# A change to a kernel

A Trainium2 kernel in raw Bass. Each change is traced through the code before it is run; then its result is given, and at the end why.

## The inputs

From the reference program:

~~~python
kernel_name = 'mk_seq_postln_d1_jaxref_r8_17b564'
~~~

The reference program's inputs, by name, type and shape:

~~~text
L0_attn_x: float32 [16, 512, 128]
L0_attn_Wz: float32 [128, 256]
L0_attn_Win: float32 [128, 648]
L0_attn_Wzg: float32 [256, 512]
L0_attn_Wout: float32 [512, 128]
L0_attn_dt_bias: float32 [8]
L0_attn_A_log: float32 [8]
L0_attn_D_param: float32 [8]
L0_ffn_P_w: float32 [64, 128]
L0_ffn_U1: float32 [12, 64]
L0_ffn_U2: float32 [12, 64]
L0_ffn_U3: float32 [12, 64]
L0_ffn_W1: float32 [12, 512, 128]
L0_ffn_W2: float32 [12, 128, 512]
L0_ffn_b2: float32 [12, 128]
~~~

## The kernel

This version passes the check below. Parts that the changes do not touch are left out, as marked.

~~~python
from contextlib import ExitStack
import numpy as np
import concourse.bass as bass
from concourse import mybir
F32 = mybir.dt.float32
F32R = mybir.dt.float32r
I32 = mybir.dt.int32
U32 = mybir.dt.uint32
ALU = mybir.AluOpType
ACT = mybir.ActivationFunctionType
AX = mybir.AxisListType
P = 128
D = 128
NB, T = 16, 512
NC = T // P
H, HD, NS = 8, 64, 64
NQ = H // 2
DI = H * HD
DZ = 2 * D
NK = DZ // P
E, TOPK = 12, 3
HID = 512
NH = HID // P
NG = E * D // T
EG = E // NG
NR = 3
B2ROW = 32
DTROW = 64
LOROW = 32
LN_EPS = 1e-5
MIX_USES = (
    [("xT", "xT", 1), ("dtB", "dt_raw", 1), ("BC", "BC", 1)]
    + [(f"z{k}", "silu", k + 1) for k in range(NK)]
    + [(f"X{c}", "Xd", c + 1) for c in range(NC)]
    + [(f"zg{q}", "zg", q + 1) for q in range(NQ)]
    + [("G", "Gm", 1), ("cum", "cumexp", 1), ("ends", "ends", 1)]
    + [(f"st{c}", "state", c + 1) for c in range(NC - 1)]
    + [("seg0", "segexp", 1)]
    + [u for q in range(NQ) for u in (
        (f"decb{q}", "decb", q + 1), (f"inter{q}", "inter", q + 1), (f"XT{q}", "skip", q + 1),
        (f"seg{2 * q + 1}", "segexp", 2 * q + 2), (f"seg{2 * q + 2}", "segexp", 2 * q + 3), (f"intra{q}", "y", q + 1))
       if u[0] != f"seg{2 * NQ}"]
    + [("out", "v", 1)]
)
MIX_USE = {u[0]: n for n, u in enumerate(MIX_USES)}
NX = 3
class Batch:
    def __init__(self, reg, off):
        self.reg, self.off = reg, off
    def prev(self):
        return Batch(self.reg, self.off - 1)
    def index(self):
        if self.reg is None:
            return self.off
        return self.reg + self.off if self.off else self.reg
class Product:
    def __init__(self, sem, name, n, step=1):
        self.sem, self.name, self.n, self.step = sem, name, n, step
        self.done = 0
def layer_program(nc, x, Wz, Win, Wzg, Wout, dt_bias, A_log, D_param, P_w, U1T, U2T, U3T, W1T, W2T, b2, out):
    ctx = ExitStack()
    with ctx:
        def sb(name, shape, dt=F32):
            return ctx.enter_context(nc.sbuf_tensor(name, shape, dt))
        w1_hi, w1_lo = sb("w1_hi", [P, E, HID], F32R), sb("w1_lo", [P, E, HID], F32R)
        w2_hi, w2_lo = sb("w2_hi", [P, NH, E * D], F32R), sb("w2_lo", [P, NH, E * D], F32R)
        wbc_hi, wbc_lo = sb("wbc_hi", [P, 2 * NS], F32R), sb("wbc_lo", [P, 2 * NS], F32R)
        wz_hi, wz_lo = sb("wz_hi", [P, DZ], F32R), sb("wz_lo", [P, DZ], F32R)
        wx_hi, wx_lo = sb("wx_hi", [P, DI], F32R), sb("wx_lo", [P, DI], F32R)
        wzg_hi, wzg_lo = sb("wzg_hi", [P, NK, DI], F32R), sb("wzg_lo", [P, NK, DI], F32R)
        wbdt = sb("wbdt", [P, P])
        wout = sb("wout", [P, NQ, D])
        router = sb("router", [P, P])
        b2_sb = sb("b2_sb", [NS, D])
        ident, upper = sb("ident", [P, P]), sb("upper", [P, P])
        strict_r = sb("strict_r", [P, P], F32R)
        pick_f, pick = sb("pick_f", [P, E]), sb("pick", [P, E], F32R)
        pairs = sb("pairs", [P, DI], F32R)
        iota_i, iota_e = sb("iota_i", [P, E], I32), sb("iota_e", [P, E])
        bias_b, neg_a, d_col = sb("bias_b", [P, H]), sb("neg_a", [P, H]), sb("d_col", [P, NQ])
        x_in = sb("x_in", [P, NC, D])
        xT = sb("xT", [P, T])
        xT_hi, xT_lo = sb("xT_hi", [P, T], F32R), sb("xT_lo", [P, T], F32R)
        BT, CT = sb("BT", [NS, T]), sb("CT", [NS, T])
        B_tok = sb("B_tok", [P, NC, NS])
        Xd = sb("Xd", [P, NC, DI])
        Ua_hi, Ua_lo = sb("Ua_hi", [P, T], F32R), sb("Ua_lo", [P, T], F32R)
        Gm = sb("Gm", [P, NC, P])
        Wt = sb("Wt", [P, 2, 2 * T])
        S = sb("S", [NS, NC - 1, DI])
        pw, ut = S[:, 0, 0:D], S[:, 0, D:2 * D]
        decb = sb("decb", [P, T])
        yt = sb("yt", [P, T])
        zg = sb("zg", [P, NQ, T])
        dt_s = sb("dt_s", [P, 6, NC * H])
        delta, a = sb("delta", [P, NC, H]), sb("a", [P, NC, H])
        a_hi, a_lo = sb("a_hi", [P, NC, H], F32R), sb("a_lo", [P, NC, H], F32R)
        ends = sb("ends", [P, (NC - 1) * H])
        total = sb("total", [NS, NC * H])
        silu = Wt[:, 0, :].rearrange("p (k t) -> p k t", k=NK)
        pairs_f = Wt[:, 1, 0:DI]
        strict = Wt[:, 0, 0:P]
        Xde = Wt[:, :, :].rearrange("p a b -> p (a b)")[:, 0:(NC - 1) * DI].rearrange("p (c n) -> p c n", c=NC - 1)
        rows = sb("rows", [P, T])
        rows_s = sb("rows_s", [P, T], F32R)
        fbuf = sb("fbuf", [P, 4, T])
        x1 = fbuf[:, 0, :].rearrange("p (c d) -> p c d", c=NC)
        x1T = fbuf[:, 1, :]
        acc = sb("acc", [P, NC, D])
        acc_odd = sb("acc_odd", [P, D])
        wide = [fbuf[:, 2, :], fbuf[:, 3, :]]
        sp_hi, sp_lo = sb("sp_hi", [P, NH, T], F32R), sb("sp_lo", [P, NH, T], F32R)
        lg = fbuf[:, 3, 0:NC * NR * E].rearrange("p (g e) -> p g e", e=E)
        mx = fbuf[:, 3, NC * NR * E:NC * NR * (E + 8)].rearrange("p (g e) -> p g e", e=8)
        ix = sb("ix", [P, NC * NR, 8], U32)
        hot = fbuf[:, 2, 0:TOPK * NC * NR * E].rearrange("p (k g e) -> p k g e", k=TOPK, g=NC * NR)
        ssum, srec = sb("ssum", [P, NC * NR]), sb("srec", [P, NC * NR])
        dw2_new, dw2 = sb("dw2_new", [P, NC, E]), sb("dw2", [P, NC, E])
        dwpad = sb("dwpad", [P, NC, DTROW])
        st6, mv, nrm = sb("st6", [P, NC, 6]), sb("mv", [P, NC, 2]), sb("nrm", [P, 6, NC])
        xb = [ctx.enter_context(nc.psum_tensor(f"mix_bank{n}", [P, T], F32)) for n in range(NX)]
        hb = [ctx.enter_context(nc.psum_tensor(f"exp_bank{n}", [P, T], F32)) for n in range(NH)]
        rb = ctx.enter_context(nc.psum_tensor("row_bank", [P, T], F32))
        prods = {}
        def product(name, n, step=1):
            prods[name] = Product(ctx.enter_context(nc.semaphore(name)), name, n, step)
        for name, n in dict(
            ps_xT=1, xT=1, xT_lo=1, ps_dtB=1, dt_raw=1, dt_v=15, dt_s=2, dt_q=1, a_split=1, ps_BC=1, BC=1,
            ps_z=NK, tanh=NK, silu=NK, silu_hi=NK, silu_lo=NK, ps_X=NC, Xd=NC, ps_zg=NQ, zg=NQ,
            ps_G=1, Gm=1, ps_cum=1, cumexp=1, cum_hi=1, cum_lo=1, ps_ends=1, ends=1, Xde=NC - 1,
            ps_st=NC - 1, state=NC - 1, st_tmp=NC - 2, ps_decb=NQ, decb=NQ, Ua=2 * NQ, Ua_lo=2 * NQ, ps_seg=2 * NQ, segexp=2 * NQ,
            W=2 * NQ, ps_inter=NQ, inter=NQ, ps_XT=NQ, skip=NQ, ps_intra=NQ, y=NQ, gated=NQ, ps_out=1, v=1,
            ln1_v=7, ln1_s=2, x1=1, ps_x1T=1, x1T=1, ps_lg=1, lg=1, rt_v=8, rt_s=1, dw=1, ps_dwT=1, dwT=1, dw_hi=1,
            dw_lo=1, ps_row=E, xw=E, xw_hi=E, xw_lo=E, ps_h=E - 1, ps_h_full=NH, gelu=NH, gelu_hi=NH, gelu_lo=NH // 2, gelu_lo_v=NH // 2, ps_b2=1, acc=1,
            ps_y=NC * NG, comb=NC * (E + 1), ln2_v=7, ln2_s=2, o=1,
        ).items():
            product(name, n)
        product("x_in", 1, 16)
        product("stored", 1, 16)
        sems = {n: ctx.enter_context(nc.semaphore("set_" + n)) for n in
                ("mix_w", "win", "wbdt", "small", "decay_par", "ring0", "ring1", "ring2", "ring3", "w_hi", "w_lo0", "w_lo1", "masks", "cast", "chain", "alog", "ps_r", "router", "pad")}
        waited = {}
        def wait(eng, name, b, k=None):
            p = prods[name]
            v = b.off * p.n * p.step + (p.n if k is None else k) * p.step
            seen = waited.setdefault(id(eng), {})
            if (b.reg is None and v <= 0) or seen.get(name, -10**9) >= v:
                return
            seen[name] = v
            eng.wait_ge(p.sem, v if b.reg is None else b.reg * (p.n * p.step) + v)
        def alone(eng):
            eng.nop(nofuse=True)
        def sig(name, ins):
            p = prods[name]
            p.done += 1
            ins.then_inc(p.sem, p.step)
        def link(eng, name, b, ins, count):
            count[0] += 1
            sig(name, ins)
            wait(eng, name, b, count[0])
        def mm3(ps, pairs, start=True, stop=True, before=lambda j: None):
            last = None
            n = len(pairs)
            for j, (s_hi, s_lo, m_hi, m_lo) in enumerate(pairs):
                before(j)
                nc.tensor.matmul(ps, s_hi, m_hi, start=start and j == 0, stop=False)
                nc.tensor.matmul(ps, s_hi, m_lo, start=False, stop=False)
                last = nc.tensor.matmul(ps, s_lo, m_hi, start=False, stop=stop and j == n - 1)
            return last
        def mix_bank(b, use):
            n = MIX_USE[use]
            if n >= NX:
                before, owner = n - NX, b
            else:
                before, owner = max(m for m in range(len(MIX_USES)) if m % NX == n), b.prev()
            _, reader, k = MIX_USES[before]
            wait(nc.tensor, reader, owner, k)
            return xb[n % NX]
        def bank_of(use):
            return xb[MIX_USE[use] % NX]
        tok = lambda c: slice(c * P, (c + 1) * P)
        PE, DVE, AC, PO, SP = nc.tensor, nc.vector, nc.scalar, nc.gpsimd, nc.sync
        NW = 2 * E
        RING = 4
# ... lines 185 to 187 left out
        def w_tile(k):
            if k < E:
                return W1T[:, k, :], w1_hi[:, k, :], w1_lo[:, k, :]
            kc, g = divmod(k - E, NG)
            cols = slice(g * T, (g + 1) * T)
            return W2T[kc * P:(kc + 1) * P, cols], w2_hi[:, kc, cols], w2_lo[:, kc, cols]
        def setup(eng):
            if eng is SP:
# ... lines 196 to 201 left out
                for k in range(NW):
                    if k == RING:
                        for j in range(2):
                            SP.dma_start(d_col[j * HD:(j + 1) * HD, :],
                                         D_param.rearrange("(q j) -> j q", j=2)[j, :].partition_broadcast(HD),
                                         allow_slow_non_contiguous=True).then_inc(sems["small"], 16)
                        SP.dma_start(wout[:, :, :], Wout.rearrange("(q p) n -> p q n", p=P)).then_inc(sems["small"], 16)
                        SP.dma_start(pw, P_w[:, :]).then_inc(sems["small"], 16)
                        SP.wait_ge(sems["pad"], 2)
                        for r, u in enumerate((U1T, U2T, U3T)):
                            SP.dma_start(ut[:, r * E:(r + 1) * E], u[:, :]).then_inc(sems["small"], 16)
                        SP.dma_start(b2_sb[B2ROW:B2ROW + E, :], b2[:, :]).then_inc(sems["small"], 16)
                    if k >= RING:
# ... lines 215 to 218 left out
            if eng is PO:
                PO.memset(wbdt[:, :], 0.0).then_inc(sems["pad"], 1)
                PO.memset(ut, 0.0).then_inc(sems["pad"], 1)
                for m, v in ((ident[:, :], 0.0), (upper[:, :], 1.0), (strict, 1.0)):
                    PO.memset(m, v).then_inc(sems["masks"], 1)
                PO.memset(pick_f[:, :], 0.0).then_inc(sems["masks"], 1)
                PO.memset(pairs_f, 0.0).then_inc(sems["masks"], 1)
                PO.memset(dwpad[:, :, :], 0.0).then_inc(sems["masks"], 1)
                PO.memset(decb[:, 0:P], 0.0).then_inc(sems["masks"], 1)
                PO.iota(iota_i[:, :], pattern=[[1, E]], base=0, channel_multiplier=0).then_inc(sems["masks"], 1)
                PO.wait_ge(sems["masks"], 8)
# ... lines 230 to 237 left out
                PO.affine_select(out=pairs_f, in_=pairs_f, compare_op=ALU.not_equal, fill=1.0, base=-DTROW,
                                 pattern=[[-1, H], [0, HD]], channel_multiplier=1).then_inc(sems["masks"], 1)
                PO.wait_ge(sems["masks"], 13)
                PO.affine_select(out=pick_f[:, :], in_=pick_f[:, :], compare_op=ALU.not_equal, fill=1.0, base=-LOROW,
                                 pattern=[[-1, E]], channel_multiplier=1).then_inc(sems["masks"], 1)
                PO.affine_select(out=pairs_f, in_=pairs_f, compare_op=ALU.not_equal, fill=1.0, base=-DTROW - LOROW,
                                 pattern=[[-1, H], [0, HD]], channel_multiplier=1).then_inc(sems["masks"], 1)
                PO.wait_ge(sems["decay_par"], 32)
                PO.wait_ge(sems["chain"], 4)
            if eng is DVE:
                DVE.wait_ge(sems["win"], 16)
                DVE.wait_ge(sems["pad"], 1)
                DVE.tensor_copy(wbdt[:, 0:NS], st_win[:, 0:NS]).then_inc(sems["wbdt"], 1)
                DVE.tensor_copy(wbdt[:, NS:NS + H], st_win[:, 2 * NS:2 * NS + H]).then_inc(sems["wbdt"], 1)
                win_parts = ((st_win[:, 0:2 * NS], wbc_hi[:, :], wbc_lo[:, :]), (st_win[:, 2 * NS + H:], wx_hi[:, :], wx_lo[:, :]))
                z_parts = ((st_wz, wz_hi[:, :], wz_lo[:, :]), (st_wzg, wzg_hi[:, :, :], wzg_lo[:, :, :]))
                for n, parts in enumerate((win_parts, z_parts)):
                    if n == 1:
                        DVE.wait_ge(sems["mix_w"], 32)
                        DVE.tensor_scalar(st_wzg, st_wzg, 0.5, None, ALU.mult).then_inc(sems["chain"], 1)
                        DVE.wait_ge(sems["chain"], 2)
                    for src, hi, _ in parts:
# ... lines 260 to 266 left out
                DVE.tensor_copy(pick[:, :], pick_f[:, :]).then_inc(sems["cast"], 1)
                DVE.tensor_copy(pairs[:, :], pairs_f).then_inc(sems["cast"], 1)
                DVE.tensor_copy(iota_e[:, :], iota_i[:, :]).then_inc(sems["cast"], 1)
                for c in range(NC):
                    DVE.tensor_copy(rows_s[:, tok(c)], decb[:, 0:P]).then_inc(sems["cast"], 1)
                DVE.wait_ge(sems["cast"], 8 + NC)
            if eng is PE:
                PE.wait_ge(sems["masks"], 15)
        def neg_a_ready(eng):
            if eng is AC:
                AC.wait_ge(sems["decay_par"], 32)
                AC.activation(neg_a[:, :], neg_a[:, :], ACT.Exp).then_inc(sems["alog"], 1)
            if eng is DVE:
                DVE.wait_ge(sems["alog"], 1)
                DVE.tensor_scalar(neg_a[:, :], neg_a[:, :], -1.0, None, ALU.mult).then_inc(sems["chain"], 1)
        def router_product(eng):
            if eng is PE:
                PE.wait_ge(sems["small"], 16 * 8)
                PE.wait_ge(sems["pad"], 2)
                PE.matmul(rb[:, 0:P], pw, ut, start=True, stop=True).then_inc(sems["ps_r"], 1)
            if eng is DVE:
                DVE.wait_ge(sems["ps_r"], 1)
                DVE.tensor_copy(router[:, :], rb[:, 0:P]).then_inc(sems["router"], 1)
        def split_expert_weights(eng, ks):
            for k in ks:
                _, hi, lo = w_tile(k)
                if eng is AC:
                    AC.wait_ge(sems[f"ring{k % RING}"], 16 * (k // RING + 1))
                    AC.copy(hi, fbuf[:, k % RING, :]).then_inc(sems["w_hi"], 1)
                if eng is (PO, DVE)[k % 2]:
                    eng.wait_ge(sems["w_hi"], k + 1)
                    eng.tensor_tensor(lo, fbuf[:, k % RING, :], hi.bitcast(F32), ALU.subtract).then_inc(sems[f"w_lo{k % 2}"], 1)
        def expert_weights_ready(eng):
            if eng in (PE, DVE, AC):
                eng.wait_ge(sems["w_lo0"], NW // 2)
                eng.wait_ge(sems["w_lo1"], NW // 2)
                eng.wait_ge(sems["w_hi"], NW)
            if eng is PE:
                eng.wait_ge(sems["router"], 1)
# ... lines 306 to 321 left out
        def mix_dt(eng, b):
# ... lines 323 to 331 left out
            if eng is AC:
                wait(AC, "ps_dtB", b)
                wait(AC, "ps_st", b.prev())
                AC.copy(B_tok[:, :, :], ps[:, :, 0:NS])
                wait(AC, "Xd", b.prev())
                sig("dt_raw", AC.copy(delta[:, :, :], ps[:, :, NS:NS + H]))
                wait(AC, "dt_v", b, 4)
                sig("dt_s", AC.activation(e, e, ACT.Exp))
                wait(AC, "dt_v", b, 5)
                sig("dt_s", AC.activation(m, u, ACT.Ln))
# ... lines 342 to 344 left out
            if eng is PO:
                n = [0]
                def step(ins):
                    link(PO, "dt_v", b, ins, n)
                    alone(PO)
                wait(PO, "dt_raw", b)
                step(PO.tensor_tensor(delta[:, :, :], delta[:, :, :], bias_b[:, :].unsqueeze(1).to_broadcast([P, NC, H]),
                                      ALU.add))
                step(PO.tensor_scalar(e, flat, 0.0, None, ALU.min))
                step(PO.tensor_scalar(flat, flat, 0.0, None, ALU.max))
                step(PO.tensor_tensor(e, e, flat, ALU.subtract))
                wait(PO, "dt_s", b, 1)
                alone(PO)
                step(PO.tensor_scalar(u, e, 1.0, None, ALU.add))
                step(PO.tensor_scalar(den, u, -1.0, None, ALU.add))
                step(PO.tensor_scalar(one, den, 0.0, None, ALU.is_equal))
                step(PO.tensor_tensor(den, den, one, ALU.add))
                wait(PO, "dt_q", b)
                step(PO.tensor_tensor(q, q, e, ALU.mult))
                wait(PO, "dt_s", b, 2)
                step(PO.tensor_tensor(q, q, m, ALU.mult))
                step(PO.tensor_tensor(one, one, e, ALU.mult))
                step(PO.tensor_tensor(q, q, one, ALU.add))
                step(PO.tensor_tensor(flat, flat, q, ALU.add))
                wait(PO, "ps_ends", b.prev())
                wait(PO, "Ua", b.prev())
                wait(PO, "Ua_lo", b.prev())
                step(PO.tensor_tensor(a[:, :, :], delta[:, :, :], neg_a[:, :].unsqueeze(1).to_broadcast([P, NC, H]), ALU.mult))
                step(PO.tensor_copy(a_hi[:, :, :], a[:, :, :]))
                sig("a_split", PO.tensor_tensor(a_lo[:, :, :], a[:, :, :], a_hi[:, :, :].bitcast(F32), ALU.subtract))
        def mix_bc(eng, b):
            if eng is PE:
                wait(PE, "xT_lo", b)
                ps = mix_bank(b, "BC")
                sig("ps_BC", mm3(ps[:, :], [(wbc_hi[:, :], wbc_lo[:, :], xT_hi[:, :], xT_lo[:, :])]))
            if eng is AC:
                wait(AC, "ps_BC", b)
                wait(AC, "ps_G", b.prev())
                wait(AC, "ps_inter", b.prev())
                AC.copy(BT[:, :], bank_of("BC")[0:NS, :])
                sig("BC", AC.copy(CT[:, :], bank_of("BC")[NS:2 * NS, :]))
        def mix_load_next(eng, b):
            if eng is SP:
                wait(SP, "ps_xT", b)
                wait(SP, "x1", b)
                sig("x_in", SP.dma_start(x_in[:, :, :], x_rows(Batch(b.reg, b.off + 1))))
        def x_rows(b):
            return x[b.index()].rearrange("(c p) d -> p c d", p=P) if b.reg is None else \
                x[bass.ds(b.index(), 1), :, :].rearrange("o (c p) d -> p (o c) d", p=P)
        def out_rows(b):
            return out[b.index()].rearrange("(c p) d -> p c d", p=P) if b.reg is None else \
                out[bass.ds(b.index(), 1), :, :].rearrange("o (c p) d -> p (o c) d", p=P)
        def mix_z(eng, b):
            for k in range(NK):
                if eng is PE:
                    wait(PE, "xT_lo", b)
                    ps = mix_bank(b, f"z{k}")
                    w = slice(k * P, (k + 1) * P)
                    sig("ps_z", mm3(ps[:, :], [(wz_hi[:, w], wz_lo[:, w], xT_hi[:, :], xT_lo[:, :])]))
                if eng is AC:
                    wait(AC, "ps_z", b, k + 1)
                    wait(AC, "ps_intra", b.prev())
                    sig("tanh", AC.activation(silu[:, k, :], bank_of(f"z{k}")[:, :], ACT.Tanh, scale=0.5))
                if eng is DVE:
                    wait(DVE, "tanh", b, k + 1)
                    sig("silu", DVE.scalar_tensor_tensor(silu[:, k, :], silu[:, k, :], 1.0, bank_of(f"z{k}")[:, :],
                                                         ALU.add, ALU.mult))
        def mix_silu_split(eng, b):
            for k in range(NK):
                if eng is AC:
                    wait(AC, "silu", b, k + 1)
                    wait(AC, "ps_y", b.prev().prev())
                    sig("silu_hi", AC.copy(sp_hi[:, k, :], silu[:, k, :]))
                if eng is PO:
                    wait(PO, "silu_hi", b, k + 1)
                    sig("silu_lo", PO.tensor_tensor(sp_lo[:, k, :], silu[:, k, :], sp_hi[:, k, :].bitcast(F32),
                                                    ALU.subtract))
        def mix_X(eng, b, cs):
            for c in cs:
                if eng is PE:
                    ps = mix_bank(b, f"X{c}")
                    sig("ps_X", mm3(ps[:, :], [(xT_hi[:, tok(c)], xT_lo[:, tok(c)], wx_hi[:, :], wx_lo[:, :])]))
                if eng is DVE:
                    wait(DVE, "ps_X", b, c + 1)
                    wait(DVE, "ps_intra", b.prev())
                    wait(DVE, "a_split", b)
                    sig("Xd", DVE.tensor_tensor(
                        Xd[:, c, :].rearrange("p (h n) -> p h n", h=H),
                        bank_of(f"X{c}")[:, :].rearrange("p (h n) -> p h n", h=H),
                        delta[:, c, :].unsqueeze(2).to_broadcast([P, H, HD]), ALU.mult))
        def mix_zg(eng, b):
            for q in range(NQ):
                if eng is PE:
                    wait(PE, "silu_lo", b)
                    ps = mix_bank(b, f"zg{q}")
                    w = slice(q * P, (q + 1) * P)
                    sig("ps_zg", mm3(ps[:, :], [(wzg_hi[:, k, w], wzg_lo[:, k, w], sp_hi[:, k, :], sp_lo[:, k, :])
                                                for k in range(NK)]))
                if eng is AC:
                    wait(AC, "ps_zg", b, q + 1)
                    wait(AC, "ps_out", b.prev())
                    sig("zg", AC.copy(zg[:, q, :], bank_of(f"zg{q}")[:, :]))
        def mix_scores(eng, b):
            if eng is PE:
                wait(PE, "BC", b)
                ps = mix_bank(b, "G")
                for c in range(NC):
                    last = PE.matmul(ps[:, tok(c)], BT[:, tok(c)], CT[:, tok(c)], start=True, stop=True)
                sig("ps_G", last)
                wait(PE, "a_split", b)
                ps = mix_bank(b, "cum")
                for c in range(1, NC):
                    last = PE.matmul(ps[DTROW:DTROW + H, tok(c - 1)], a[:, c, :], upper[:, :], start=True, stop=True)
                sig("ps_cum", last)
                ps = mix_bank(b, "ends")
                for part, first in ((a_hi, True), (a_lo, False)):
                    PE.matmul(ps[:, 0:(NC - 1) * H], strict_r[:, :], part[:, 0:NC - 1, :].rearrange("p c h -> p (c h)"),
                              start=first, stop=not first)
                sig("ps_ends", PE.matmul(ps[0:NS, 64:64 + NC * H], upper[:, P - 1:P].to_broadcast([P, NS]), a[:, :, :].rearrange("p c h -> p (c h)"),
                                         start=True, stop=True))
            R = slice(DTROW, DTROW + H)
            cols = (NC - 1) * P
            if eng is DVE:
                wait(DVE, "ps_G", b)
                wait(DVE, "W", b.prev())
                sig("Gm", DVE.tensor_tensor(Gm[:, :, :], bank_of("G")[:, :].rearrange("p (c t) -> p c t", c=NC),
                                            upper[:, :].unsqueeze(1).to_broadcast([P, NC, P]), ALU.mult))
                wait(DVE, "cumexp", b)
                wait(DVE, "ps_decb", b.prev())
                sig("cum_hi", DVE.tensor_copy(rows_s[R, 0:cols], rows[R, 0:cols]))
                wait(DVE, "cum_hi", b)
                sig("cum_lo", DVE.tensor_tensor(rows_s[DTROW + LOROW:DTROW + LOROW + H, 0:cols], rows[R, 0:cols],
                                                rows_s[R, 0:cols].bitcast(F32), ALU.subtract))
            if eng is AC:
                wait(AC, "ps_cum", b)
                wait(AC, "cum_lo", b.prev())
                sig("cumexp", AC.activation(rows[R, 0:cols], bank_of("cum")[R, 0:cols], ACT.Exp))
                wait(AC, "ps_ends", b)
                wait(AC, "Xde", b.prev())
                wait(AC, "state", b.prev())
                AC.activation(ends[:, :], bank_of("ends")[:, 0:(NC - 1) * H], ACT.Exp)
                sig("ends", AC.activation(total[:, :], bank_of("ends")[0:NS, 64:64 + NC * H], ACT.Exp))
            if eng is PO:
                for c in range(NC - 1):
                    wait(PO, "ends", b)
                    wait(PO, "Xd", b, c + 1)
                    wait(PO, "silu_lo", b)
                    sig("Xde", PO.tensor_tensor(
                        Xde[:, c, :].rearrange("p (h n) -> p h n", h=H), Xd[:, c, :].rearrange("p (h n) -> p h n", h=H),
                        ends[:, c * H:(c + 1) * H].unsqueeze(2).to_broadcast([P, H, HD]), ALU.mult))
        def mix_states(eng, b):
            for c in range(NC - 1):
                if eng is PE:
                    wait(PE, "Xde", b, c + 1)
                    ps = mix_bank(b, f"st{c}")
                    sig("ps_st", PE.matmul(ps[0:NS, :], B_tok[:, c, :], Xde[:, c, :], start=True, stop=True))
                if eng is DVE:
                    wait(DVE, "ps_st", b, c + 1)
                    wait(DVE, "ps_inter", b.prev())
                    if c == 0:
                        sig("state", DVE.tensor_copy(S[:, 0, :], bank_of("st0")[0:NS, :]))
                    else:
                        wait(DVE, "state", b, c)
                        sig("st_tmp", DVE.tensor_tensor(
                            S[:, c, :].rearrange("p (h n) -> p h n", h=H),
                            S[:, c - 1, :].rearrange("p (h n) -> p h n", h=H),
                            total[:, c * H:(c + 1) * H].unsqueeze(2).to_broadcast([NS, H, HD]), ALU.mult))
                        wait(DVE, "st_tmp", b, c)
                        sig("state", DVE.tensor_tensor(S[:, c, :], S[:, c, :], bank_of(f"st{c}")[0:NS, :], ALU.add))
        def mix_mask(eng, b, u, both=PO):
            HF = NC // 2
            q, f = divmod(u, 2)
            shape = [P, HF, 2, P]
            for on, name, dst, src in ((PO, "Ua", Ua_hi, a_hi), (both, "Ua_lo", Ua_lo, a_lo)):
                if eng is on:
                    wait(on, "a_split", b)
                    wait(on, "ps_seg", b if u else b.prev(), u if u else None)
                    sig(name, on.tensor_tensor(dst[:, :].rearrange("p (c j t) -> p c j t", c=HF, j=2),
                                               upper[:, :].unsqueeze(1).unsqueeze(1).to_broadcast(shape),
                                               src[:, f * HF:(f + 1) * HF, 2 * q:2 * q + 2].bitcast(F32).unsqueeze(3)
                                               .to_broadcast(shape), ALU.mult))
        def mix_decay(eng, b, u, lo_on=PO):
            q, f = divmod(u, 2)
            HF = NC // 2
            cs = slice(f * HF, (f + 1) * HF)
            half = slice(f * T, (f + 1) * T)
            if eng is PE:
                wait(PE, "Ua", b, u + 1)
                wait(PE, "Ua_lo", b, u + 1)
                ps = mix_bank(b, f"seg{u}")
                PE.matmul(ps[:, :], strict_r[:, :], Ua_hi[:, :], start=True, stop=False)
                sig("ps_seg", PE.matmul(ps[:, :], strict_r[:, :], Ua_lo[:, :], start=False, stop=True))
            if u + 1 < 2 * NQ:
                mix_mask(eng, b, u + 1, lo_on)
            if eng is AC:
                wait(AC, "ps_seg", b, u + 1)
                wait(AC, "ps_st", b)
                if q >= 2:
                    wait(AC, "ps_intra", b, q - 1)
                sig("segexp", AC.activation(Wt[:, q % 2, half], bank_of(f"seg{u}")[:, :], ACT.Exp))
            if eng is DVE:
                wait(DVE, "segexp", b, u + 1)
                wv = Wt[:, q % 2, half].rearrange("p (c j t) -> p c j t", c=HF, j=2)
                sig("W", DVE.tensor_tensor(wv, wv, Gm[:, cs, :].unsqueeze(2).to_broadcast([P, HF, 2, P]), ALU.mult))
        def mix_skip(eng, b, q):
            R = slice(DTROW, DTROW + LOROW + H)
            cols = (NC - 1) * P
            if eng is PE:
                wait(PE, "cum_lo", b)
                ps = mix_bank(b, f"decb{q}")
                sig("ps_decb", PE.matmul(ps[:, 0:cols], pairs[R, q * P:(q + 1) * P], rows_s[R, 0:cols], start=True, stop=True))
                wait(PE, "state", b)
                ps = mix_bank(b, f"inter{q}")
                for c in range(1, NC):
                    last = PE.matmul(ps[:, tok(c)], S[:, c - 1, q * P:(q + 1) * P], CT[:, tok(c)], start=True, stop=True)
                sig("ps_inter", last)
                ps = mix_bank(b, f"XT{q}")
                w = slice(q * P, (q + 1) * P)
                sig("ps_XT", mm3(ps[:, :], [(wx_hi[:, w], wx_lo[:, w], xT_hi[:, :], xT_lo[:, :])]))
            if eng is AC:
                wait(AC, "ps_decb", b, q + 1)
                wait(AC, "skip", b if q else b.prev(), q if q else None)
                sig("decb", AC.copy(decb[:, P:T], bank_of(f"decb{q}")[:, 0:cols]))
            if eng is DVE:
                wait(DVE, "ps_inter", b, q + 1)
                wait(DVE, "decb", b, q + 1)
                sig("inter", DVE.tensor_tensor(decb[:, P:T], bank_of(f"inter{q}")[:, P:T], decb[:, P:T], ALU.mult))
                wait(DVE, "ps_XT", b, q + 1)
                wait(DVE, "inter", b, q + 1)
                wait(DVE, "gated", b if q else b.prev(), q if q else None)
                sig("skip", DVE.scalar_tensor_tensor(yt[:, :], bank_of(f"XT{q}")[:, :], d_col[:, q:q + 1], decb[:, :],
                                                     ALU.mult, ALU.add))
        def mix_intra(eng, b, q):
            if eng is PE:
                wait(PE, "W", b, 2 * q + 2)
                ps = mix_bank(b, f"intra{q}")
                for c in range(NC):
                    for j in range(2):
                        h = 2 * q + j
                        at = (c * 2 + j) * P
                        last = PE.matmul(ps[j * HD:(j + 1) * HD, tok(c)], Xd[:, c, h * HD:(h + 1) * HD],
                                         Wt[:, q % 2, at:at + P], start=True, stop=True)
                sig("ps_intra", last)
            if eng is DVE:
                wait(DVE, "ps_intra", b, q + 1)
                wait(DVE, "skip", b, q + 1)
                sig("y", DVE.tensor_tensor(yt[:, :], bank_of(f"intra{q}")[:, :], yt[:, :], ALU.add))
                wait(DVE, "y", b, q + 1)
                wait(DVE, "zg", b, q + 1)
                sig("gated", DVE.tensor_tensor(zg[:, q, :], yt[:, :], zg[:, q, :], ALU.mult))
        def mix_out(eng, b):
            if eng is PE:
                wait(PE, "gated", b)
                ps = mix_bank(b, "out")
                for c in range(NC):
                    for q in range(NQ):
                        last = PE.matmul(ps[:, tok(c)], zg[:, q, tok(c)], wout[:, q, :], start=(q == 0), stop=(q == NQ - 1))
                sig("ps_out", last)
            if eng is DVE:
                wait(DVE, "ps_out", b)
                sig("v", DVE.tensor_tensor(x_in[:, :, :], bank_of("out")[:, :].rearrange("p (c d) -> p c d", c=NC),
                                           x_in[:, :, :], ALU.add))
        def norm_stats(eng, b, pre, src):
            veps, lnv, r0 = (nrm[:, k, :] for k in range(3))
# ... lines 609 to 618 left out
            if eng is AC:
# ... lines 620 to 622 left out
                sig(pre + "_s", AC.activation(r0, lnv, ACT.Exp, scale=-0.5))
        def norm_apply(eng, b, pre, src, dst, done, before_write):
            veps, lnv, r0, t0, t1, rstd = (nrm[:, k, :] for k in range(6))
            if eng is DVE:
# ... lines 627 to 639 left out
        def route_norm(eng, b):
            if eng is DVE:
                wait(DVE, "v", b)
            norm_stats(eng, b, "ln1", x_in)
            norm_apply(eng, b, "ln1", x_in, x1, "x1", lambda: wait(DVE, "acc", b.prev()))
        def route_transpose(eng, b):
            if eng is PE:
                wait(PE, "x1", b)
                wait(PE, "acc", b.prev())
                for c in range(NC):
                    last = PE.transpose(rb[:, tok(c)], x1[:, c, :], ident[:, :])
                sig("ps_x1T", last)
            if eng is AC:
                wait(AC, "ps_x1T", b)
                wait(AC, "xw", b.prev())
                sig("x1T", AC.copy(x1T, rb[:, :]))
# ... lines 656 to 668 left out
        def route_weights(eng, b):
            NGR = NC * NR
# ... lines 671 to 724 left out
        def expert_prep(eng, b, e):
            expert_row(eng, b, e)
            expert_split(eng, b, e)
# ... lines 728 to 792 left out
        def expert_b2(eng, b):
            R = slice(B2ROW, B2ROW + E)
# ... lines 795 to 805 left out
        def expert_out(eng, b, c, gs=range(NG)):
# ... lines 807 to 816 left out
                    def gelu_ready(k):
                        if m == 0:
                            wait(PE, ("gelu_lo", "gelu_lo_v")[k % 2], b, k // 2 + 1)
# ... lines 820 to 837 left out
        def expert_norm_stats(eng, b):
            if eng is DVE:
                wait(DVE, "comb", b)
            norm_stats(eng, b, "ln2", acc)
        def expert_norm(eng, b):
            norm_apply(eng, b, "ln2", acc, acc, "o", lambda: None)
            store(eng, b)
        def store(eng, b):
            if eng is SP:
                wait(SP, "o", b)
                sig("stored", SP.dma_start(out_rows(b), acc[:, :, :]))
        def experts(eng, b, es, ahead):
            for e in es:
                while ahead[0] <= min(e + 2, E - 1):
                    expert_prep(eng, b, ahead[0])
                    ahead[0] += 1
                expert_in(eng, b, e)
        def body(eng, b, front_next, norm_before=True):
            p, nxt = b.prev(), Batch(b.reg, b.off + 1)
            ahead = [4]
# ... lines 858 to 992 left out
        def _(eng):
            program(SP)
        @block.tensor
        def _(eng):
            program(PE)
        @block.vector
        def _(eng):
            program(DVE)
        @block.scalar
        def _(eng):
            program(AC)
        @block.gpsimd
        def _(eng):
            program(PO)
# ... lines 1007 to 1009 left out
def kernel(L0_attn_x, L0_attn_Wz, L0_attn_Win, L0_attn_Wzg, L0_attn_Wout, L0_attn_dt_bias, L0_attn_A_log,
# ... lines 1011 to 1024 left out
    aps = [nc.dram_tensor("in_" + k, v.shape, mybir.dt.from_np(v.dtype), kind="ExternalInput").ap() for k, v in arrays.items()]
    res = nc.dram_tensor("result", (NB, T, D), F32, kind="ExternalOutput").ap()
# ... lines 1027 to 1030 left out
~~~

## The check

Each version is built for the chip and then run in the instruction-level simulator with its race detector on. The run must end, and the outputs must be finite and agree with the reference within bounds. A version can fail by a data race, a semaphore race, a deadlock, NaN or inf, wrong values, a read of memory that it has not written, or a refusal by the build. The simulator fills memory that was never written with NaN and refuses most reads of bytes that still belong to an earlier tile.

## Change 1, to the kernel above

~~~diff
--- before.py
+++ after.py
@@ -33,17 +33,19 @@
     + [(f"z{k}", "silu", k + 1) for k in range(NK)]
     + [(f"X{c}", "Xd", c + 1) for c in range(NC)]
     + [(f"zg{q}", "zg", q + 1) for q in range(NQ)]
-    + [("G", "Gm", 1), ("cum", "cumexp", 1), ("ends", "ends", 1)]
-    + [(f"st{c}", "state", c + 1) for c in range(NC - 1)]
+    + [("G0", "Gm", 1), ("G1", "Gm", 1), ("cum", "cumexp", 1), ("ends", "ends", 1)]
+    + [("st01", "state", 2), ("st2", "state", 3)]
     + [("seg0", "segexp", 1)]
     + [u for q in range(NQ) for u in (
-        (f"decb{q}", "decb", q + 1), (f"inter{q}", "inter", q + 1), (f"XT{q}", "skip", q + 1),
+        (f"decb{q}", "inter", q + 1), (f"inter{q}", "inter", q + 1), (f"XT{q}", "skip", q + 1),
         (f"seg{2 * q + 1}", "segexp", 2 * q + 2), (f"seg{2 * q + 2}", "segexp", 2 * q + 3), (f"intra{q}", "y", q + 1))
        if u[0] != f"seg{2 * NQ}"]
     + [("out", "v", 1)]
 )
 MIX_USE = {u[0]: n for n, u in enumerate(MIX_USES)}
 NX = 3
+def half(c):
+    return slice(c // (NC // 2) * NS, c // (NC // 2) * NS + NS)
 class Batch:
     def __init__(self, reg, off):
         self.reg, self.off = reg, off
@@ -81,14 +83,14 @@
         x_in = sb("x_in", [P, NC, D])
         xT = sb("xT", [P, T])
         xT_hi, xT_lo = sb("xT_hi", [P, T], F32R), sb("xT_lo", [P, T], F32R)
-        BT, CT = sb("BT", [NS, T]), sb("CT", [NS, T])
+        BT, CT = sb("BT", [P, T]), sb("CT", [P, T])
         B_tok = sb("B_tok", [P, NC, NS])
         Xd = sb("Xd", [P, NC, DI])
         Ua_hi, Ua_lo = sb("Ua_hi", [P, T], F32R), sb("Ua_lo", [P, T], F32R)
         Gm = sb("Gm", [P, NC, P])
         Wt = sb("Wt", [P, 2, 2 * T])
-        S = sb("S", [NS, NC - 1, DI])
-        pw, ut = S[:, 0, 0:D], S[:, 0, D:2 * D]
+        S = sb("S", [P, NC - 1, DI])
+        pw, ut = S[0:P_w.shape[0], 0, 0:D], S[0:P_w.shape[0], 0, D:2 * D]
         decb = sb("decb", [P, T])
         yt = sb("yt", [P, T])
         zg = sb("zg", [P, NQ, T])
@@ -96,7 +98,7 @@
         delta, a = sb("delta", [P, NC, H]), sb("a", [P, NC, H])
         a_hi, a_lo = sb("a_hi", [P, NC, H], F32R), sb("a_lo", [P, NC, H], F32R)
         ends = sb("ends", [P, (NC - 1) * H])
-        total = sb("total", [NS, NC * H])
+        total = sb("total", [P, NC * H])
         silu = Wt[:, 0, :].rearrange("p (k t) -> p k t", k=NK)
         pairs_f = Wt[:, 1, 0:DI]
         strict = Wt[:, 0, 0:P]
@@ -128,7 +130,7 @@
             ps_xT=1, xT=1, xT_lo=1, ps_dtB=1, dt_raw=1, dt_v=15, dt_s=2, dt_q=1, a_split=1, ps_BC=1, BC=1,
             ps_z=NK, tanh=NK, silu=NK, silu_hi=NK, silu_lo=NK, ps_X=NC, Xd=NC, ps_zg=NQ, zg=NQ,
             ps_G=1, Gm=1, ps_cum=1, cumexp=1, cum_hi=1, cum_lo=1, ps_ends=1, ends=1, Xde=NC - 1,
-            ps_st=NC - 1, state=NC - 1, st_tmp=NC - 2, ps_decb=NQ, decb=NQ, Ua=2 * NQ, Ua_lo=2 * NQ, ps_seg=2 * NQ, segexp=2 * NQ,
+            ps_st=2, state=NC - 1, st_tmp=NC - 2, ps_decb=NQ, decb=NQ, Ua=2 * NQ, Ua_lo=2 * NQ, ps_seg=2 * NQ, segexp=2 * NQ,
             W=2 * NQ, ps_inter=NQ, inter=NQ, ps_XT=NQ, skip=NQ, ps_intra=NQ, y=NQ, gated=NQ, ps_out=1, v=1,
             ln1_v=7, ln1_s=2, x1=1, ps_x1T=1, x1T=1, ps_lg=1, lg=1, rt_v=8, rt_s=1, dw=1, ps_dwT=1, dwT=1, dw_hi=1,
             dw_lo=1, ps_row=E, xw=E, xw_hi=E, xw_lo=E, ps_h=E - 1, ps_h_full=NH, gelu=NH, gelu_hi=NH, gelu_lo=NH // 2, gelu_lo_v=NH // 2, ps_b2=1, acc=1,
@@ -381,8 +383,11 @@
                 wait(AC, "ps_BC", b)
                 wait(AC, "ps_G", b.prev())
                 wait(AC, "ps_inter", b.prev())
-                AC.copy(BT[:, :], bank_of("BC")[0:NS, :])
-                sig("BC", AC.copy(CT[:, :], bank_of("BC")[NS:2 * NS, :]))
+                for c0 in range(0, NC, NC // 2):
+                    cols = slice(c0 * P, (c0 + NC // 2) * P)
+                    AC.copy(BT[half(c0), cols], bank_of("BC")[0:NS, cols])
+                    last = AC.copy(CT[half(c0), cols], bank_of("BC")[NS:2 * NS, cols])
+                sig("BC", last)
         def mix_load_next(eng, b):
             if eng is SP:
                 wait(SP, "ps_xT", b)
@@ -447,9 +452,9 @@
         def mix_scores(eng, b):
             if eng is PE:
                 wait(PE, "BC", b)
-                ps = mix_bank(b, "G")
-                for c in range(NC):
-                    last = PE.matmul(ps[:, tok(c)], BT[:, tok(c)], CT[:, tok(c)], start=True, stop=True)
+                ps = mix_bank(b, "G0"), mix_bank(b, "G1")
+                for c in (0, 2, 1, 3):
+                    last = PE.matmul(ps[c // 2][:, tok(c)], BT[half(c), tok(c)], CT[half(c), tok(c)], start=True, stop=True)
                 sig("ps_G", last)
                 wait(PE, "a_split", b)
                 ps = mix_bank(b, "cum")
@@ -460,15 +465,18 @@
                 for part, first in ((a_hi, True), (a_lo, False)):
                     PE.matmul(ps[:, 0:(NC - 1) * H], strict_r[:, :], part[:, 0:NC - 1, :].rearrange("p c h -> p (c h)"),
                               start=first, stop=not first)
-                sig("ps_ends", PE.matmul(ps[0:NS, 64:64 + NC * H], upper[:, P - 1:P].to_broadcast([P, NS]), a[:, :, :].rearrange("p c h -> p (c h)"),
+                sig("ps_ends", PE.matmul(ps[:, 64:64 + NC * H], upper[:, P - 1:P].to_broadcast([P, P]), a[:, :, :].rearrange("p c h -> p (c h)"),
                                          start=True, stop=True))
             R = slice(DTROW, DTROW + H)
             cols = (NC - 1) * P
             if eng is DVE:
                 wait(DVE, "ps_G", b)
                 wait(DVE, "W", b.prev())
-                sig("Gm", DVE.tensor_tensor(Gm[:, :, :], bank_of("G")[:, :].rearrange("p (c t) -> p c t", c=NC),
-                                            upper[:, :].unsqueeze(1).to_broadcast([P, NC, P]), ALU.mult))
+                for n, g in enumerate(("G0", "G1")):
+                    cs = slice(n * NC // 2, (n + 1) * NC // 2)
+                    last = DVE.tensor_tensor(Gm[:, cs, :], bank_of(g)[:, :].rearrange("p (c t) -> p c t", c=NC)[:, cs, :],
+                                             upper[:, :].unsqueeze(1).to_broadcast([P, NC // 2, P]), ALU.mult)
+                sig("Gm", last)
                 wait(DVE, "cumexp", b)
                 wait(DVE, "ps_decb", b.prev())
                 sig("cum_hi", DVE.tensor_copy(rows_s[R, 0:cols], rows[R, 0:cols]))
@@ -483,7 +491,7 @@
                 wait(AC, "Xde", b.prev())
                 wait(AC, "state", b.prev())
                 AC.activation(ends[:, :], bank_of("ends")[:, 0:(NC - 1) * H], ACT.Exp)
-                sig("ends", AC.activation(total[:, :], bank_of("ends")[0:NS, 64:64 + NC * H], ACT.Exp))
+                sig("ends", AC.activation(total[:, :], bank_of("ends")[:, 64:64 + NC * H], ACT.Exp))
             if eng is PO:
                 for c in range(NC - 1):
                     wait(PO, "ends", b)
@@ -493,24 +501,28 @@
                         Xde[:, c, :].rearrange("p (h n) -> p h n", h=H), Xd[:, c, :].rearrange("p (h n) -> p h n", h=H),
                         ends[:, c * H:(c + 1) * H].unsqueeze(2).to_broadcast([P, H, HD]), ALU.mult))
         def mix_states(eng, b):
-            for c in range(NC - 1):
-                if eng is PE:
-                    wait(PE, "Xde", b, c + 1)
-                    ps = mix_bank(b, f"st{c}")
-                    sig("ps_st", PE.matmul(ps[0:NS, :], B_tok[:, c, :], Xde[:, c, :], start=True, stop=True))
-                if eng is DVE:
-                    wait(DVE, "ps_st", b, c + 1)
+            if eng is PE:
+                for use, cs in (("st01", (0, 1)), ("st2", (2,))):
+                    ps = mix_bank(b, use)
+                    for c in cs:
+                        wait(PE, "Xde", b, cs[-1] + 1)
+                        last = PE.matmul(ps[half(c + 1), :], B_tok[:, c, :], Xde[:, c, :], start=True, stop=True)
+                    sig("ps_st", last)
+            if eng is DVE:
+                for c in range(NC - 1):
+                    ps = bank_of("st2" if c == 2 else "st01")[half(c + 1), :]
+                    wait(DVE, "ps_st", b, 2 if c == 2 else 1)
                     wait(DVE, "ps_inter", b.prev())
                     if c == 0:
-                        sig("state", DVE.tensor_copy(S[:, 0, :], bank_of("st0")[0:NS, :]))
+                        sig("state", DVE.tensor_copy(S[half(1), 0, :], ps))
                     else:
                         wait(DVE, "state", b, c)
                         sig("st_tmp", DVE.tensor_tensor(
-                            S[:, c, :].rearrange("p (h n) -> p h n", h=H),
-                            S[:, c - 1, :].rearrange("p (h n) -> p h n", h=H),
-                            total[:, c * H:(c + 1) * H].unsqueeze(2).to_broadcast([NS, H, HD]), ALU.mult))
+                            S[half(c + 1), c, :].rearrange("p (h n) -> p h n", h=H),
+                            S[half(c), c - 1, :].rearrange("p (h n) -> p h n", h=H),
+                            total[half(c), c * H:(c + 1) * H].unsqueeze(2).to_broadcast([NS, H, HD]), ALU.mult))
                         wait(DVE, "st_tmp", b, c)
-                        sig("state", DVE.tensor_tensor(S[:, c, :], S[:, c, :], bank_of(f"st{c}")[0:NS, :], ALU.add))
+                        sig("state", DVE.tensor_tensor(S[half(c + 1), c, :], S[half(c + 1), c, :], ps, ALU.add))
         def mix_mask(eng, b, u, both=PO):
             HF = NC // 2
             q, f = divmod(u, 2)
@@ -551,12 +563,14 @@
             cols = (NC - 1) * P
             if eng is PE:
                 wait(PE, "cum_lo", b)
-                ps = mix_bank(b, f"decb{q}")
-                sig("ps_decb", PE.matmul(ps[:, 0:cols], pairs[R, q * P:(q + 1) * P], rows_s[R, 0:cols], start=True, stop=True))
+                psd = mix_bank(b, f"decb{q}")
+                PE.matmul(psd[:, 0:cols], pairs[R, q * P:(q + 1) * P], rows_s[R, 0:cols], start=True, stop=True)
                 wait(PE, "state", b)
                 ps = mix_bank(b, f"inter{q}")
-                for c in range(1, NC):
-                    last = PE.matmul(ps[:, tok(c)], S[:, c - 1, q * P:(q + 1) * P], CT[:, tok(c)], start=True, stop=True)
+                for c, dst in ((2, ps[:, tok(2)]), (1, psd[:, cols:T]), (3, ps[:, tok(3)])):
+                    last = PE.matmul(dst, S[half(c), c - 1, q * P:(q + 1) * P], CT[half(c), tok(c)], start=True, stop=True)
+                    if c == 1:
+                        sig("ps_decb", last)
                 sig("ps_inter", last)
                 ps = mix_bank(b, f"XT{q}")
                 w = slice(q * P, (q + 1) * P)
@@ -568,7 +582,8 @@
             if eng is DVE:
                 wait(DVE, "ps_inter", b, q + 1)
                 wait(DVE, "decb", b, q + 1)
-                sig("inter", DVE.tensor_tensor(decb[:, P:T], bank_of(f"inter{q}")[:, P:T], decb[:, P:T], ALU.mult))
+                DVE.tensor_tensor(decb[:, P:2 * P], bank_of(f"decb{q}")[:, cols:T], decb[:, P:2 * P], ALU.mult)
+                sig("inter", DVE.tensor_tensor(decb[:, 2 * P:T], bank_of(f"inter{q}")[:, 2 * P:T], decb[:, 2 * P:T], ALU.mult))
                 wait(DVE, "ps_XT", b, q + 1)
                 wait(DVE, "inter", b, q + 1)
                 wait(DVE, "gated", b if q else b.prev(), q if q else None)
~~~

### Trace

1. Hunks in order.
- Bank list: G becomes G0/G1, st0..st2 become st01/st2, and the reader of decb{q} becomes inter.
- New global `half(c)`: c=0,1 give partitions 0:64, c=2,3 give 64:128.
- BT, CT, S, total grow to P partitions; pw/ut take `P_w.shape[0]` rows.
- ps_st counts 2 per batch.
- BC copies become four; G matmuls use two banks; total is produced on 128 partitions; Gm is two DVE ops.
- States use partition halves and grouped matmuls.
- inter for c=1 goes to columns 384:512 of the decb bank, and `ps_decb` moves to that matmul; inter becomes two DVE ops.

2. Bank list. The old total is 3+2+4+4+3+3+1+23+1 = 44. The new one has 4 then 2 where 3 and 3 stood, so also 44. New indices: zg0..zg3 9..12, G0 13, G1 14, cum 15, ends 16, st01 17, st2 18, seg0 19, decb0 20, inter0 21, XT0 22, seg1 23, seg2 24, intra0 25; last seg7 41, intra3 42, out 43. Everything from st01 on keeps its old index, so the wrap waits (intra3, out, seg7) are unchanged.

3. Releases, first trips. G0 waits zg 2, G1 waits zg 3, cum waits zg 4. ends (bank 1) waits Gm 1, st01 (bank 2) waits Gm 1, st2 (bank 0) waits cumexp, seg0 waits ends, decb0 waits state 2, inter0 waits state 3, seg1 waits inter 1. Each names the last reader of the bank it takes. Middle trip: decb1 (26) waits segexp 2 for seg1, and seg3 (29) waits inter 2. Last: seg7 (41) waits inter 4.

4. Can ends waiting for Gm lock? `ps_G` is signalled before PE reaches ends. DVE computes Gm after `ps_G` and the previous W, before it waits for cumexp. cum is already issued by then. No cycle in the printed function.

5. Can seg1 waiting for inter 1 lock? inter 1 needs ps_inter 1 and decb 1. PE issues both products before seg1, and AC's decb needs ps_decb 1 plus the previous skip. A lock would need DVE or AC to place decay u=1 before skip 0. The call order is in left-out body lines; the bank list puts decb, inter, XT ahead of seg1, and nothing printed contradicts the same order elsewhere.

6. BC and G. Trip c0=0 copies columns 0:256 to partitions 0:64 of BT and CT; c0=2 copies 256:512 to 64:128. G matmuls read `BT[half(c), tok(c)]`: c=0,1 lie in the first part, c=2,3 in the second, all written. Both operands start at the same partition, 0 or 64. Overwriting is held by ps_G and ps_inter of the previous batch. The printed users of CT all use half(c).

7. Row tiles in G. c=0 and c=1 read rows 0:64 and write G0; c=2 and c=3 read rows 64:128 and write G1. Each bank sees one row tile. Gm trip n=0 reads columns 0:256 of G0, n=1 columns 256:512 of G1: exactly the written parts.

8. Is the unsignalled first Gm op complete when Gm is counted? The Trainium skill (PSUM page) calls the VectorE queue strict FIFO, and the signal sits on the second engine op. ScalarE's BC copies have the same form; that queue is FIFO as well.

9. total: the ones column broadcast to 128 gives the chunk sum on all partitions; the output is 128×32 at columns 64:96, apart from columns 0:24. Its start flag clears bits, not the finished data at 0:24. AC waits ps_ends, then the previous state, before writing.

10. States. c=0 writes partitions 0:64 of st01, c=1 64:128 of st01, c=2 64:128 of st2; K is 128 for all. PE waits Xde 2, then 3. DVE: c=0 and c=1 wait ps_st 1, c=2 waits ps_st 2. c=0 fills S[0:64,0]. c=1 reads S[0:64,0] and total[0:64,8:16], writes S[64:128,1], then adds st01[64:128]. c=2 reads S[64:128,1] and total[64:128,16:24], writes S[64:128,2]. Both SBUF inputs start in one quadrant each time. The shift from 0 to 64 at the output leaves inputs aligned. The remaining printed ps_st waits take the full count, now 2.

11. Inter reads S[half(c), c-1]: c=1 S[0:64,0], c=2 S[64:128,1], c=3 S[64:128,2]. All were written by step 10, and CT agrees.

12. Decb bank. decb fills columns 0:384 and c=1 fills 384:512. The second start=True clears has_written bits only, so the 384 columns stay. `ps_decb` follows both writes, so AC never reads the bank while PE writes it. DVE waits ps_inter and decb before reading it, so AC is finished as well. The next writer waits inter, not decb: needed, and present.

13. Different row tiles in one bank? decb contracts R = 64:104, c=1 contracts 0:64, same bank and quadrants. The PSUM page warns that two row tiles writing one bank at the same time collide. Between them stands c=2, whose rows 64:128 share decb's row groups, so it cannot stream beside decb; the skill's TensorE page has matmuls start and end in program order. c=1 thus starts after c=2 starts. decb's drain tail is not excluded by a semaphore, since `state` does not depend on it. This stays a possible, not certain, conflict. In the inter bank, c=2 and c=3 share one row tile.

14. Mapping. decb columns 0:128 are chunk 1, which AC puts at decb[:,128:256]; the first DVE op multiplies that by decb bank 384:512. The second multiplies 256:512 by inter columns 256:512. skip waits inter. Correct.

15. pw/ut: the old DMA filled 64 rows from P_w, so shape[0] is 64 and the bytes are as before. `half` is rebound only as a local slice inside mix_decay. The tensors that were 64 partitions already reserved their bytes on all 128, so space is unchanged. rows_s is released by ps_decb, now later than its read.

16. Forecast: indices, partitions and releases agree. The riskiest new access is c=1's write into the decb bank; the same-row c=2 matmul between, with in-order matmuls, is what orders it. A bank conflict there ranks as the leading alternative, a hang from unseen call order next.

Verdict before the run: it passes the check (chance of passing: 72 in 100).

### Result

The version failed with a data race.

~~~text
PsumBankConflict: PSUM bank conflict (core 0): PE WRITE(mix_bank2) and the earlier PE WRITE(mix_bank2) both use PSUM bank 2, partitions 0-31, and nothing orders them: the earlier instruction is PE instruction #70 and engine PE is only synchronized with PE instructions through #67. PSUM collision: two Tensor Engine matmuls from different row tiles (stationary operands at SBUF partitions 64 and 0, tiling mode 64x128) write the same PSUM bank quadrant (partitions 0-127 and 0-127) without ordering. The PE array runs different row tiles of one tiling mode concurrently; on trn2 this is NRT error 1004 (PSUM_COLLISION) at 4 or more fp32 columns per matmul and silently wrong sums at 1-2 columns.
Prior Instruction I-292 :  PE Matmult wait:S[state]>=2 out=[dt.float32@mix_bank2_set:[[512, 128], [1, 384]]] in=[dt.float32r@rows_s_set+32768:[[512, 40], [1, 384]], dt.float32r@pairs_set+32768:[[512, 40], [1, 128]]] start_tensor_calc=True stop_tensor_calc=True tile_size=(64, 128) tile_position=(64, 0) 
Current Instruction I-295 :  PE Matmult out=[dt.float32@mix_bank2_set+384:[[512, 128], [1, 128]]] in=[dt.float32@CT_set+128:[[512, 64], [1, 128]], dt.float32@S_set:[[1536, 64], [1, 128]]] start_tensor_calc=True stop_tensor_calc=True tile_size=(64, 128) tile_position=(0, 0)  update:S[ps_decb]++1
~~~

## Trying a fix

Step 13 found this fault: #70 (I-292) is the decb product, tile (64, 0), and I-295 the c=1 product, tile (0, 0), both in mix_bank2. PE is synchronized only through #67, so PE must wait for decb's own increment, while AC still waits for both.

~~~diff
--- before.py
+++ after.py
@@ -131,5 +131,5 @@
             ps_z=NK, tanh=NK, silu=NK, silu_hi=NK, silu_lo=NK, ps_X=NC, Xd=NC, ps_zg=NQ, zg=NQ,
             ps_G=1, Gm=1, ps_cum=1, cumexp=1, cum_hi=1, cum_lo=1, ps_ends=1, ends=1, Xde=NC - 1,
-            ps_st=2, state=NC - 1, st_tmp=NC - 2, ps_decb=NQ, decb=NQ, Ua=2 * NQ, Ua_lo=2 * NQ, ps_seg=2 * NQ, segexp=2 * NQ,
+            ps_st=2, state=NC - 1, st_tmp=NC - 2, ps_decb=2 * NQ, decb=NQ, Ua=2 * NQ, Ua_lo=2 * NQ, ps_seg=2 * NQ, segexp=2 * NQ,
             W=2 * NQ, ps_inter=NQ, inter=NQ, ps_XT=NQ, skip=NQ, ps_intra=NQ, y=NQ, gated=NQ, ps_out=1, v=1,
             ln1_v=7, ln1_s=2, x1=1, ps_x1T=1, x1T=1, ps_lg=1, lg=1, rt_v=8, rt_s=1, dw=1, ps_dwT=1, dwT=1, dw_hi=1,
@@ -565,8 +565,10 @@
                 wait(PE, "cum_lo", b)
                 psd = mix_bank(b, f"decb{q}")
-                PE.matmul(psd[:, 0:cols], pairs[R, q * P:(q + 1) * P], rows_s[R, 0:cols], start=True, stop=True)
+                sig("ps_decb", PE.matmul(psd[:, 0:cols], pairs[R, q * P:(q + 1) * P], rows_s[R, 0:cols], start=True, stop=True))
                 wait(PE, "state", b)
                 ps = mix_bank(b, f"inter{q}")
                 for c, dst in ((2, ps[:, tok(2)]), (1, psd[:, cols:T]), (3, ps[:, tok(3)])):
+                    if c == 1:
+                        wait(PE, "ps_decb", b, 2 * q + 1)
                     last = PE.matmul(dst, S[half(c), c - 1, q * P:(q + 1) * P], CT[half(c), tok(c)], start=True, stop=True)
                     if c == 1:
@@ -577,5 +579,5 @@
                 sig("ps_XT", mm3(ps[:, :], [(wx_hi[:, w], wx_lo[:, w], xT_hi[:, :], xT_lo[:, :])]))
             if eng is AC:
-                wait(AC, "ps_decb", b, q + 1)
+                wait(AC, "ps_decb", b, 2 * q + 2)
                 wait(AC, "skip", b if q else b.prev(), q if q else None)
                 sig("decb", AC.copy(decb[:, P:T], bank_of(f"decb{q}")[:, 0:cols]))
~~~

PE waits for count 2q+1, which the decb product alone completes, so the c=1 write is ordered after it. AC waits for 2q+2 and cannot read the bank between the writes. The batch total becomes 8, and DVE's printed full-count wait follows it. No cycle arises, since the awaited matmul is already issued. A left-out line with an explicit ps_decb count, or a second fault behind this one, is the remaining risk. Chance of passing: 84 in 100.

The patched version passed the check.

The run confirms that PE's wait on the decb product's own increment clears the collision, with AC held to the second count; it was not run on a chip. This cures the fault: the wait counts a matmul's completion. It gives up the overlap of c=1, and of what PE queues behind it, with decb's tail; c=2 is still issued before the wait. Whether left-out lines use `ps_decb` is not shown, but nothing failed.

## Why change 1 failed

The deciding rule stands in the message and in the Trainium skill's PSUM page: matmuls from different row tiles of one tiling mode may not write one bank and quadrant at the same time, and software must synchronize them. Disjoint columns do not help, and for the check neither does the c=2 matmul between, which signals nothing.

Before the change the decb bank held one matmul, and the three inter products, all on partitions 0 to 63, had a bank to themselves.

A chip may be exposed too: the page measured error 1004 at 4 or more fp32 columns, against 384 and 128 here. Whether c=2 spaces this pair enough there was not run.

The trace in hindsight. Step 13 found the very pair and left it as "a possible, not certain, conflict". It wrote of c=2 that its rows 64:128 "share decb's row groups, so it cannot stream beside decb", and step 16 said that this "is what orders it". That clause of step 16 is the false one.

The assumption was that program order plus a same-row neighbour counts as ordering. The TensorE page has matmuls start and end in order, but also shows different row tiles in flight together a few nanoseconds apart. Step 13 itself recorded that no semaphore excluded decb's tail.

The printed code showed it: the decb matmul carried no `sig` of its own, and `ps_decb` came only with c=1. Step 7 had noted for G that "Each bank sees one row tile"; the decb bank breaks that pattern.

The hang of step 5 did not appear: the patched version keeps decb's release on `inter`, and the bank list as the change left it. The recounted indices of steps 2 and 3 hold.

To carry over. When a change packs a second matmul into a PSUM bank already being written, compare the start partitions of the stationary operands; if they are different row tiles of one tiling mode and the quadrants overlap, require between them a semaphore wait that cannot pass before the first matmul has completed, or an explicit drain on PE, whatever the columns or the matmuls between. Where it is a wait, the increment waited for may be the first matmul's own or that of a later matmul, since matmuls complete in order.
